# A change to a kernel

A Trainium2 kernel in raw Bass. Each change is traced through the code before it is run; then its result is given, and at the end why.

## The inputs

From the reference program:

~~~python
kernel_name = 'mk_sandwich_d1_jaxref_r8_205f3d'
~~~

The reference program's inputs, by name, type and shape:

~~~text
L0_attn_x: float32 [2, 1024, 128]
L0_attn_Wq: float32 [128, 128]
L0_attn_Wk: float32 [128, 128]
L0_attn_Wv: float32 [128, 256]
L0_attn_Wg: float32 [128, 256]
L0_attn_Wgk1: float32 [128, 16]
L0_attn_Wgk2: float32 [16, 128]
L0_attn_bgk2: float32 [128]
L0_attn_Wo: float32 [256, 128]
L0_attn_rms_w: float32 [64]
L0_ffn_wqkv: float32 [2, 128, 1536]
L0_ffn_q_scale: float32 [2, 64]
L0_ffn_k_scale: float32 [2, 64]
L0_ffn_wo: float32 [2, 512, 128]
L0_ffn_ln_g: float32 [2, 128]
L0_ffn_ln_b: float32 [2, 128]
L0_ffn_w1: float32 [2, 128, 682]
L0_ffn_b1: float32 [2, 682]
L0_ffn_w2: float32 [2, 341, 128]
L0_ffn_b2: float32 [2, 128]
~~~

## The kernel

This version passes the check below. Parts that the changes do not touch are left out, as marked.

~~~python
from contextlib import ExitStack
import concourse.bass as bass
from concourse import mybir
F32 = mybir.dt.float32
BF16 = mybir.dt.bfloat16
U32 = mybir.dt.uint32
ALU = mybir.AluOpType
ACT = mybir.ActivationFunctionType
AX = mybir.AxisListType
P = 128
EPS = 1e-5
LN2 = 0.6931471805599453
def wait(engine, semaphore, count):
    if isinstance(count, int) and count <= 0:
        return
    engine.wait_ge(semaphore, count)
def build_program(nc, x, Wq, Wk, Wv, Wg, Wgk1, Wgk2, bgk2, Wo, rms_w,
# ... lines 18 to 21 left out
    NT = B * TILES_PER_BATCH
# ... lines 23 to 28 left out
    DEPTH, _, QKV = wqkv.shape
# ... lines 30 to 34 left out
    HID = w2.shape[1]
    NJ = (HID + P - 1) // P
    ROWS = [min(P, HID - j * P) for j in range(NJ)]
    GROUP = 4
    assert B == 2 and D == P and 2 * CH == P and 2 * W == P
    ctx = ExitStack()
    with ctx:
        def sb(name, cols, dt=F32):
            return ctx.enter_context(nc.sbuf_tensor(name, [P, cols], dt))
# ... lines 44 to 57 left out
        scales = sb("scales", DEPTH * 2 * DH)
        wqk_sb = sb("wqk_sb", 2 * P)
        wvg_sb = sb("wvg_sb", 2 * GV)
        wgk1_sb = sb("wgk1_sb", RANK)
        wgk1_t = sb("wgk1_t", P)
# ... lines 63 to 71 stand in the diff
        wqkv_sb = sb("wqkv_sb", DEPTH * QKV)
        wo_sb = sb("wo_sb", DEPTH * PAIRS * D)
        w1_sb = sb("w1_sb", DEPTH * 2 * HID)
        w2_sb = sb("w2_sb", DEPTH * NJ * D)
        def b1_col(l, half, j):
            at = B1_AT + (l * 2 + half) * NJ + j
# ... lines 78 to 81 left out
        stream = [(ping, pong)[l % 2] for l in range(DEPTH + 1)]
# ... lines 83 to 86 left out
        hid = sb("hid", 2 * NJ * GROUP * P)
        gelu = sb("gelu", 2 * GROUP * P)
        PW, VW = B * P, B * GV
        a_t, v_sb = hid[:, 0:2 * VW], hid[:, NJ * GROUP * P:NJ * GROUP * P + 2 * VW]
# ... lines 91 to 139 left out
        mv_z = sb("mv_z", 2)
        ln_z = sb("ln_z", 1)
        rstd_z = sb("rstd_z", 1)
        zn = sb("zn", 2 * P)
        st_o = sb("st_o", NT * 6)
        mv_o = sb("mv_o", NT * 2)
        ln_o = sb("ln_o", NT)
        rstd_o = sb("rstd_o", NT)
        shift_o = sb("shift_o", NT)
        ON_ACT = 6
        xo, res = x_in, stream[DEPTH - 1]
        d = sems("d_ident d_const d_masks d_x0 d_x1 d_x2 d_low d_qk d_vg d_out_w d_gcols d_rms d_qkv d_cols d_scales d_tab d_ffn d_half d_out")
        s = sems(
# ... lines 153 to 157 left out
            "osq_ready oss_ready oln_ready or_ready og1_ready og2_ready ogt_done ogt_ready y_done y_stats y_aggr "
            "y_ln y_rstd yn_ready x1_ready f_stats f_aggr f_ln f_rstd xf_ready "
# ... lines 160 to 166 stand in the diff
            at = (n % B) * (T + 1) + (n // B) * P
            return h_t[:, at:at + P]
        block = ctx.enter_context(nc.Block())
        def iterate(engine, step, first=-2, end=NT + 2, before={}):
            for k in range(first, end):
                if k in before:
                    before[k]()
                step(k, k % 2)
        def staged(fn, k, parity, lag, *args):
# ... lines 176 to 178 left out
            fn(n, (parity + lag) % 2, *args)
        def paired(fn, k, lag):
            if 0 <= k + lag < NP:
                fn(k + lag, (k + lag) % 2)
# ... lines 183 to 189 left out
        def both(first, lo, hi):
            return psum[:, first * 512:(first + 2) * 512].rearrange("p (i x) -> p i x", i=2)[:, :, lo:hi]
# ... lines 192 to 198 stand in the diff
            return min(count, most) if isinstance(count, int) else count
        @block.sync
        def _(sp):
# ... lines 202 to 220 left out
            for l in range(DEPTH):
# ... lines 222 to 226 left out
            sp.dma_start(wqkv_sb[:, :].rearrange("p (l n) -> p l n", l=DEPTH),
                         wqkv.rearrange("l k n -> k l n")).then_inc(d["d_qkv"], 16)
            sp.dma_start(wo_sb[:, :].rearrange("p (l c n) -> p l c n", l=DEPTH, c=PAIRS),
                         wo.rearrange("l (c p) n -> p l c n", p=P)).then_inc(d["d_qkv"], 16)
            sp.dma_start(w1_sb[:, :].rearrange("p (l n) -> p l n", l=DEPTH),
                         w1.rearrange("l k n -> k l n")).then_inc(d["d_ffn"], 16)
            w2v = w2_sb[:, :].rearrange("p (l c n) -> p l c n", l=DEPTH, c=NJ)
            for l in range(DEPTH):
                sp.dma_start(w2v[:, l, 0:NJ - 1, :],
                             w2[l, 0:(NJ - 1) * P, :].rearrange("(c p) n -> p c n", p=P)).then_inc(d["d_ffn"], 16)
                sp.dma_start(w2v[0:ROWS[-1], l, NJ - 1, :], w2[l, (NJ - 1) * P:HID, :]).then_inc(d["d_ffn"], 16)
                sp.dma_start(w2v[ROWS[-1]:ROWS[-1] + 1, l, NJ - 1, :], b2[l:l + 1, :]).then_inc(d["d_ffn"], 16)
            with nc.allow_non_contiguous_dma(reason="per-partition columns of the small vectors"):
                sp.dma_start(columns[:, 4:4 + DEPTH], ln_g.rearrange("l p -> p l")).then_inc(d["d_cols"], 16)
                sp.dma_start(columns[:, 4 + DEPTH:4 + 2 * DEPTH],
                               ln_b.rearrange("l p -> p l")).then_inc(d["d_cols"], 16)
                for l in range(DEPTH):
                    for half in range(2):
                        at = B1_AT + (l * 2 + half) * NJ
                        sp.dma_start(columns[:, at:at + NJ - 1],
                                       b1[l, half * HID:half * HID + (NJ - 1) * P].rearrange("(j p) -> p j", p=P)
                                       ).then_inc(d["d_cols"], 16)
                        sp.dma_start(columns[0:ROWS[-1], at + NJ - 1:at + NJ],
                                       b1[l, half * HID + (NJ - 1) * P:(half + 1) * HID].rearrange("(p a) -> p a", a=1)
                                       ).then_inc(d["d_cols"], 16)
            for l in range(DEPTH):
                for n in range(NT):
                    N = NT * l + n
                    at = (n % 4) * D
                    sp.wait_ge(s["mid_ready"], N + 1)
                    wait(sp, s["zn_ready"], N - 3)
# ... lines 258 to 264 left out
            for g in range(NG - 1):
                sp.wait_ge(s["res_ready"], g + 1)
                for b in range(B):
                    t0 = g * GROUP // B
                    sp.dma_start(out[b, t0 * P:(t0 + GROUP // B) * P, :].rearrange("(t p) d -> p t d", p=P),
                                 ov[:, g * GROUP + b:(g + 1) * GROUP:B, :]).then_inc(d["d_out"], 16)
# ... lines 271 to 275 left out
            sp.wait_ge(d["d_out"], 16 * (B * (NG - 1) + 2))
        @block.gpsimd
        def _(pool):
# ... lines 279 to 298 left out
            def first_cos_table():
                pool.wait_ge(d["d_tab"], 2 * 16)
                pool.wait_ge(d["d_scales"], 2 * DEPTH * 16)
# ... lines 302 to 316 left out
            def decayed(o, u, par, c):
                pool.tensor_tensor(o.rearrange("p (b v) -> p b v", b=B), u[:, :].rearrange("p (b v) -> p b v", b=B),
                                   dlast[:, par * 2 * B + c:(par + 1) * 2 * B:2].unsqueeze(2).to_broadcast([P, B, GDV]),
                                   ALU.mult).then_inc(s[("s1_ready", "s0_ready")[c]], 1)
# ... lines 321 to 331 left out
            def gate_values(t, par):
# ... lines 333 to 335 left out
                pool.tensor_tensor(gate[:, c], gate_in[:, c], gate_sig[:, :], ALU.mult).then_inc(s["gate_ready"], 1)
            def gate_o(t, par):
# ... lines 338 to 341 left out
                pool.tensor_tensor(og2[:, c], og1[:, :], gate[:, c], ALU.mult).then_inc(s["og2_ready"], 1)
# ... lines 343 to 346 left out
            def normalise_f(t, par):
                wait(pool, s["f_rstd"], t + 1)
                for b in range(B):
                    at = par * B + b
                    ins = pool.tensor_scalar(tile_of(stream[0], t * B + b), tile_of(x_attn, t * B + b),
                                             mv_f[:, 2 * at:2 * at + 1], rstd_f[:, at:at + 1], ALU.subtract, ALU.mult)
# ... lines 353 to 363 left out
            iterate(pool, gla_step, first=-3, end=NP, before={4: first_cos_table, 6: lambda: sin_table(0)})
            normalise_f(NP - 2, NP % 2)
            for l in range(DEPTH):
                base = NT * l
                def rotate_add(n, par):
                    N = base + n
                    wait(pool, s["rot_ready"], N + 1)
                    wait(pool, s["qkt_done"], N - 1)
                    wait(pool, s["vup_ready"], base + max(n - 1, 0))
                    a, b, o = (t.rearrange("p (h e r) -> p h e r", e=2, r=DH // 2) for t in
                               (rot1[:, :], rot2[:, :], qr[:, par * 2 * INNER:(par + 1) * 2 * INNER]))
                    pool.tensor_tensor(o, a, b[:, :, ::-1, :], ALU.add).then_inc(s["add_ready"], 1)
                def scale_qk(n, par):
# ... lines 377 to 379 left out
                    wait(pool, s["vup_ready"], base + max(n - 1, 0))
                    a = qr[:, par * 2 * INNER:(par + 1) * 2 * INNER].rearrange("p (h e) -> p h e", e=DH)
                    pool.tensor_tensor(a, a, inv[:, :].unsqueeze(2).to_broadcast([P, 2 * AH, DH]), ALU.mult
                                       ).then_inc(s["qr_ready"], 1)
                def mix_values(n, par):
# ... lines 385 to 388 left out
                    pool.tensor_scalar(v_mix[0:W, (n % 4) * W_:(n % 4 + 1) * W_], v_cur[0:W, par * W_:(par + 1) * W_],
                                       1.0, 0.0, ALU.mult, ALU.add).then_inc(s["vlow_ready"], 1)
                def keep_values(n, par):
# ... lines 392 to 397 left out
                    pool.tensor_scalar(v_mix[W:P, at:at + W_], v_cur[W:P, par * W_:(par + 1) * W_], 1.0, 0.0, ALU.mult, ALU.add
                                       ).then_inc(s["vup_ready"], 1)
# ... lines 400 to 403 left out
                    staged(rotate_add, k, par, 2)
                step(-2, 0)
# ... lines 406 to 417 stand in the diff
                pool.wait_ge(s["xo_ready"], min(2 * (g + 1), ON_ACT // 2))
                wait(pool, s["xo_act_ready"], (g + 1) * GROUP - ON_ACT)
                pool.tensor_tensor(res[:, c], xo[:, c], x_attn[:, c], ALU.add).then_inc(s["res_ready"], 1)
        @block.tensor
        def _(pe):
# ... lines 423 to 531 left out
            def transpose_o(t, par):
                wait(pe, s["og2_ready"], t + 1)
                for i in range(2 * B):
                    ins = pe.transpose(bank[6 + i // 2][:, HC + i % 2 * P:HC + (i % 2 + 1) * P],
                                       og2[:, par * VW + i * P:par * VW + (i + 1) * P], ident)
                ins.then_inc(s["ogt_done"], 1)
# ... lines 538 to 563 left out
            iterate(pe, gla_step, first=-3, end=NP)
            gla_transpose_o, gla_project_out = transpose_o, project_out
# ... lines 566 to 572 stand in the diff
                    ins = mm(bank[block_banks(b)[half]][0:ROWS[j], :], w1_sb[:, at:at + ROWS[j]],
                             z_t[:, g * FB:(g + 1) * FB])
                ins.then_inc(s["h1_done"], 1)
            def hidden_products(m, g, half):
# ... lines 577 to 583 stand in the diff
                    o = bank[product_bank(g, half)][:, i * P:(i + 1) * P]
                    for j in range(NJ):
                        K = P if j < NJ - 1 else ROWS[j] + 1
                        at = ((G % 2) * NJ + j) * FB + i * P
# ... lines 588 to 603 stand in the diff
                base = NT * l
                wl = wqkv_sb[:, l * QKV:(l + 1) * QKV]
                def free_bank(n, gla, ffn, left=0):
                    if isinstance(n, int) and n == 0:
                        for name in gla if l == 0 else ():
                            pe.wait_ge(s[name], NP)
                        if l:
                            a_layer = {"hid_ready": NG * NJ, "ffn_ready": 2 * NG}[ffn]
                            pe.wait_ge(s[ffn], a_layer * l - left)
                def transpose_in(n, par):
                    N = base + n
                    free_bank(n, ("xnt_ready", "kabs_ready", "gmin_ready"), "hid_ready", NG * NJ - 4)
# ... lines 616 to 621 stand in the diff
                    wait(pe, s["z_ready"], N - 6)
                    pe.transpose(p_mix[:, 0:P], tile_of(stream[l], n), ident).then_inc(s["xtr_done"], 1)
                def project_qk(n, par):
                    N = base + n
                    wait(pe, s["ht_ready"], N + 1)
# ... lines 627 to 633 stand in the diff
                    N = base + n
                    free_bank(n, ("v_ready", "gin_ready"), "ffn_ready")
                    wait(pe, s["ht_ready"], N + 1)
                    wait(pe, s["vcur_ready"], N)
                    wait(pe, s["ot_ready"], N - 1)
                    mm(p_vo[:, :], h_cols(n), wl[:, 2 * INNER:3 * INNER]).then_inc(s["v_done"], 1)
                def transpose_qk(n, par):
                    N = base + n
                    free_bank(n, ("atm_ready", "kdtok_ready", "u1_ready"), "hid_ready")
                    wait(pe, s["qr_ready"], N + 1)
                    wait(pe, s["on_ready"], N - 1)
# ... lines 645 to 648 left out
                def scores(n, par):
# ... lines 650 to 654 left out
                    wait(pe, s["pt0_ready"], N)
                    wait(pe, s["pt1_ready"], N)
# ... lines 657 to 687 left out
                def weigh_values(n, par):
                    N = base + n
                    wait(pe, s["qkt_ready"], capped(N + 2, base + NT))
                    wait(pe, s["vcur_ready"], N + 1)
                    wait(pe, s["vlow_ready"], N + 1)
                    wait(pe, s["vup_ready"], base + max(n - 1, 0))
                    for a in range(2):
                        wait(pe, s[("pt0_ready", "pt1_ready")[a]], N + 1)
# ... lines 696 to 702 left out
                def transpose_o(n, par):
                    N = base + n
                    wait(pe, s["on_ready"], N + 1)
                    wait(pe, s["vcur_ready"], capped(N + 2, base + NT))
                    wait(pe, s["ot_ready"], N)
                    for c in range(PAIRS):
                        ins = pe.transpose(p_vo[:, c * P:(c + 1) * P], o_n[:, c * P:(c + 1) * P], ident)
                    ins.then_inc(s["ot_done"], 1)
                def project_o(n, par):
                    N = base + n
                    wait(pe, s["ot_ready"], N + 1)
                    wait(pe, s["ht_ready"], capped(N + 5, base + NT))
                    wait(pe, s["z_ready"], N - 2)
                    wait(pe, s["mid_ready"], N)
                    for c in range(PAIRS):
                        ins = mm(p_mix[:, P:2 * P], o_t[:, c * P:(c + 1) * P], wo_sb[:, (l * PAIRS + c) * D:(l * PAIRS + c + 1) * D],
                                 start=(c == 0), stop=(c == PAIRS - 1))
                    ins.then_inc(s["wo_done"], 1)
                def transpose_z(n, par):
                    N = base + n
                    wait(pe, s["zn_ready"], N + 1)
                    wait(pe, s["mid_ready"], capped(N + 3, base + NT))
                    wait(pe, s["ht_ready"], capped(N + 7, base + NT))
                    wait(pe, s["z_ready"], N)
                    pe.transpose(p_mix[:, 3 * P:4 * P], zn[:, par * P:(par + 1) * P], ident).then_inc(s["zt_done"], 1)
                def attn_step(k, par):
                    staged(scores, k, par, 0)
# ... lines 730 to 733 left out
                    staged(project_o, k, par, -1)
                    staged(transpose_probs, k, par, 0)
# ... lines 736 to 754 stand in the diff
                        pe.wait_ge(d["d_qkv"], 32)
                        pe.wait_ge(s["yn_ready"], NP - 1)
                    transpose_in(0, 0)
                def enter_on():
# ... lines 759 to 772 stand in the diff
            act.dma_start(wqk_sb[:, P:2 * P], Wk).then_inc(d["d_qk"], 16)
            act.dma_start(wvg_sb[:, 0:GV], Wv).then_inc(d["d_vg"], 16)
            act.dma_start(wvg_sb[:, GV:2 * GV], Wg).then_inc(d["d_vg"], 16)
            act.preload_act_table_set("natural_log_exp_and_others")
# ... lines 777 to 855 left out
            def copy_o_t(t, par):
                wait(act, s["ogt_done"], t + 1)
                wait(act, s["y_done"], t - 1)
                act.activation(og_t[:, par * VW:(par + 1) * VW].rearrange("p (i x) -> p i x", i=2), both(6, HC, 512), ACT.Copy).then_inc(s["ogt_ready"], 1)
# ... lines 860 to 881 left out
            def gla_step(k, par):
# ... lines 883 to 887 left out
                paired(copy_o_t, k, -1)
# ... lines 889 to 902 left out
                paired(copy_xn_t, k, 2)
                paired(copy_v, k, 1)
# ... lines 905 to 922 stand in the diff
                base = NT * l
                def copy_h_t(n, par):
                    N = base + n
                    at = (n % B) * (T + 1) + (n // B) * P
                    wait(act, s["xtr_done"], N + 1)
                    if n == 0:
                        wait(act, s["v_done"], base)
                        wait(act, s["qk_done"], base)
                    act.activation(h_t[0:D // 2, at:at + P], p_mix[0:D // 2, 0:P], ACT.Copy)
                    act.activation(h_t[D // 2:P, at + 1:at + 1 + P], p_mix[D // 2:P, 0:P], ACT.Copy
                                   ).then_inc(s["ht_ready"], 1)
                def squares(n, par):
                    N = base + n
                    wait(act, s["rot_ready"], N + 1)
                    wait(act, s["ss_ready"], N)
                    act.activation(sq[:, :], p_qk[:, :], ACT.Square).then_inc(s["sq_ready"], 1)
# ... lines 939 to 959 left out
                def copy_probs_t(n, par):
                    N = base + n
                    wait(act, s["pv_done"], N)
                    for a in range(2):
                        wait(act, s[("pt0_done", "pt1_done")[a]], N + 1)
                        act.activation(probs_t[:, a * 512:(a + 1) * 512], p_sc[:, a * 512:(a + 1) * 512], ACT.Copy
                                       ).then_inc(s[("pt0_ready", "pt1_ready")[a]], 1)
                def copy_o_t(n, par):
                    N = base + n
                    wait(act, s["ot_done"], N + 1)
                    wait(act, s["wo_done"], N)
                    act.activation(o_t[:, :], p_vo[:, :], ACT.Copy).then_inc(s["ot_ready"], 1)
                def copy_v_cur(n, par):
# ... lines 973 to 976 left out
                    wait(act, s["vup_ready"], N - 1)
# ... lines 978 to 980 left out
                def ln_of_z(n, par):
                    N = base + n
                    wait(act, s["z_aggr"], N + 1)
                    act.activation(ln_z[:, :], mv_z[:, 1:2], ACT.Ln, bias=eps_col).then_inc(s["z_ln"], 1)
                def rstd_of_z(n, par):
                    N = base + n
                    wait(act, s["z_ln"], N + 1)
                    wait(act, s["zn_ready"], N)
                    act.activation(rstd_z[:, :], ln_z[:, :], ACT.Exp, scale=-0.5).then_inc(s["z_rstd"], 1)
                def copy_z_t(n, par):
                    N = base + n
                    wait(act, s["zt_done"], N + 1)
                    act.activation(z_t[:, bass.ds(n * P, P)], p_mix[:, 3 * P:4 * P], ACT.Identity,
                                   bias=lnb_col[l], scale=lng_col[l]).then_inc(s["z_ready"], 1)
                def attn_step(k, par):
                    staged(ln_of_squares, k, par, 1)
                    staged(inverse_norms, k, par, 1)
                    staged(copy_o_t, k, par, -1)
                    if k + 3 > 1:
                        staged(copy_h_t, k, par, 3)
# ... lines 1001 to 1003 left out
                    staged(rstd_of_z, k, par, -2)
                    staged(copy_qk_t, k, par, 1)
                    staged(copy_probs_t, k, par, 0)
# ... lines 1007 to 1022 stand in the diff
                act.activation(ln_o[:, n0:n1], mv_o[:, 2 * n0 + 1:2 * n1:2], ACT.Ln, bias=eps_col
                               ).then_inc(s["lno_ready"], 1)
                act.wait_ge(s["lno_ready"], i + 1)
                act.activation(rstd_o[:, n0:n1], ln_o[:, n0:n1], ACT.Exp, scale=-0.5).then_inc(s["rstdo_ready"], 1)
                if i == 0:
                    act.wait_ge(s["shifto_ready"], 1)
                    for n in range(ON_ACT, NT - GROUP):
                        act.activation(tile_of(xo, n), tile_of(stream[DEPTH], n), ACT.Identity,
                                       bias=shift_o[:, n:n + 1], scale=rstd_o[:, n:n + 1]
                                       ).then_inc(s["xo_act_ready"], 1)
        @block.vector
# ... lines 1034 to 1039 stand in the diff
            def stats(buf, st, t, par):
                for b in range(B):
# ... lines 1042 to 1058 left out
            def decay_min(t, par):
# ... lines 1060 to 1064 left out
                dve.tensor_scalar(gk_min[:, :], b_xg, bgk2_col, 0.0, ALU.add, ALU.min
                                  ).then_inc(s["gmin_ready"], 1)
            def decay_cumulate(t, par):
# ... lines 1068 to 1072 left out
                dve.tensor_tensor_scan(cum[:, :], keep, logsig[:, :], 0.0, ALU.mult, ALU.add
                                       ).then_inc(s["cum_ready"], 1)
            def decay_k(t, par):
# ... lines 1076 to 1079 left out
                dve.tensor_tensor(kd[:, par * PW:(par + 1) * PW], b_qk[:, PW:2 * PW], dec_k[:, :], ALU.mult
                                  ).then_inc(s["kd_ready"], 1)
            def decay_q(t, par):
# ... lines 1083 to 1085 left out
                dve.scalar_tensor_tensor(out=qg[:, par * PW:(par + 1) * PW], in0=b_qk[:, 0:PW], scalar=float(GDK) ** -0.5,
                                         in1=dec_q[:, :], op0=ALU.mult, op1=ALU.mult).then_inc(s["qg_ready"], 1)
# ... lines 1088 to 1122 left out
            def scale_o(t, par):
                wait(dve, s["or_ready"], t + 1)
                wait(dve, s["og2_ready"], t)
                dve.tensor_tensor(og1[:, :].rearrange("p (g i v) -> p i g v", i=2, v=GDV),
                                  both(6, 0, HC).rearrange("p i (g v) -> p i g v", v=GDV),
                                  o_r[:, :].rearrange("p (i g) -> p i g", i=2).unsqueeze(3)
                                  .to_broadcast([P, 2, B * GH // 2, GDV]), ALU.mult).then_inc(s["og1_ready"], 1)
# ... lines 1130 to 1137 left out
            def normalise_y(t, par):
                wait(dve, s["y_rstd"], t + 1)
                wait(dve, s["x1_ready"], t - 1)
                for b in range(B):
                    at = par * B + b
                    ins = dve.tensor_scalar(yn[:, at * P:(at + 1) * P], y_cols(t)[:, b * D:(b + 1) * D], mv_y[:, 2 * at:2 * at + 1],
                                            rstd_y[:, at:at + 1], ALU.subtract, ALU.mult)
# ... lines 1145 to 1181 left out
            iterate(dve, gla_step, first=-3, end=NP, before={-2: copy_gate_weights, NP - 1: cast_consts})
            def add_ffn(m, g, half):
                G = m * NG + g
                n0 = g * GROUP + 2 * half
                dve.wait_ge(s["h2_done"], 2 * G + half + 1)
                dve.tensor_tensor(stream[m + 1][:, n0 * D:(n0 + 2) * D],
                                  bank[product_bank(g, half)][:, half * 2 * D:(half + 1) * 2 * D],
                                  middle[:, (n0 + 2) * D:(n0 + 4) * D], ALU.add).then_inc(s["ffn_ready"], 1)
                if m == DEPTH - 1:
                    dve.wait_ge(s["ffn_ready"], 2 * G + half + 1)
                    for n in (n0, n0 + 1):
                        dve.bn_stats(st_o[:, 6 * n:6 * n + 6], tile_of(stream[m + 1], n)).then_inc(s["sto_ready"], 1)
                    for n in (n0, n0 + 1):
                        dve.wait_ge(s["sto_ready"], n + 1)
                        dve.bn_aggr(mv_o[:, 2 * n:2 * n + 2], st_o[:, 6 * n:6 * n + 6]).then_inc(s["mvo_ready"], 1)
            def normalise_out(n):
                dve.wait_ge(s["rstdo_ready"], 1 if n < NT - GROUP else 2 + (n - (NT - GROUP)) // 2)
                for m in (n, n + 1):
# ... lines 1200 to 1208 stand in the diff
                            wait(dve, s["h2_done"], 2 * (m * NG + g - 1))
                        at = (((m * NG + g) % 2) * NJ + j) * FB
                        dve.scalar_tensor_tensor(out=hid[0:ROWS[j], at:at + FB],
                                                 in0=bank[block_banks(g * NJ + j)[0]][0:ROWS[j], :], scalar=b1_col(m, 0, j),
                                                 in1=gelu[0:ROWS[j], (i % 2) * FB:(i % 2 + 1) * FB],
# ... lines 1214 to 1234 stand in the diff
                base = NT * l
                def rotate(n, par):
                    N = base + n
                    if n == 0:
                        dve.wait_ge(s["table_ready"], l + 1)
                    wait(dve, s["qk_done"], N + 1)
                    wait(dve, s["add_ready"], N)
                    x = p_qk[:, :].rearrange("p (i h e) -> p i h e", i=2, e=DH)
                    for table, o in ((cos_t, rot1), (sin_t, rot2)):
                        tab = table[:, (n // B) * 2 * DH:(n // B + 1) * 2 * DH].rearrange("p (i e) -> p i e", i=2)
                        ins = dve.tensor_tensor(o[:, :].rearrange("p (i h e) -> p i h e", i=2, e=DH), x,
                                                tab.unsqueeze(2).to_broadcast([P, 2, AH, DH]), ALU.mult)
                    ins.then_inc(s["rot_ready"], 1)
                def sum_squares(n, par):
                    N = base + n
                    wait(dve, s["sq_ready"], N + 1)
                    wait(dve, s["ssc_ready"], N)
                    dve.tensor_reduce(ss[:, :], sq[:, :].rearrange("p (h e) -> p h e", e=DH), AX.X, ALU.add
                                      ).then_inc(s["ss_ready"], 1)
                def bound_squares(n, par):
                    N = base + n
                    wait(dve, s["ss_ready"], N + 1)
                    wait(dve, s["ssl_ready"], N)
                    dve.tensor_scalar(ssc[:, :], ss[:, :], 1e-24, None, ALU.max).then_inc(s["ssc_ready"], 1)
# ... lines 1259 to 1266 left out
                def subtract_max(n, par, a):
# ... lines 1268 to 1270 left out
                    dve.tensor_tensor(heads_of(probs, a, par * AH * P), heads_of(p_sc, a),
                                      neg_max[:, a * PAIRS:(a + 1) * PAIRS].unsqueeze(2).to_broadcast([P, PAIRS, P]), ALU.add
# ... lines 1273 to 1276 left out
                def row_reciprocals(n, par):
                    N = base + n
                    wait(dve, s["pv_done"], N + 1)
                    wait(dve, s["on_ready"], N)
                    dve.reciprocal(row_rec[:, :].rearrange("p (a c e) -> p a c e", a=2, e=1), weighed(DH, 1)
                                   ).then_inc(s["rec_ready"], 1)
                def normalise_o(n, par):
                    N = base + n
                    wait(dve, s["rec_ready"], N + 1)
                    wait(dve, s["ot_done"], N)
                    dve.tensor_tensor(o_n[:, :].rearrange("p (c a e) -> p a c e", a=2, e=DH), weighed(0, DH),
                                      row_rec[:, :].rearrange("p (a c) -> p a c", a=2).unsqueeze(3)
                                      .to_broadcast([P, 2, PAIRS, DH]), ALU.mult).then_inc(s["on_ready"], 1)
                def add_attention(n, par):
                    N = base + n
                    wait(dve, s["wo_done"], N + 1)
                    dve.tensor_tensor(middle[:, bass.ds((n + 2) * D, D)], p_mix[:, P:2 * P], tile_of(stream[l], n),
                                      ALU.add).then_inc(s["mid_ready"], 1)
                def stats_z(n, par):
                    N = base + n
                    wait(dve, d["d_half"], 48 * (N + 1))
                    wait(dve, s["z_aggr"], N)
                    dve.bn_stats(st_z[:, :], hcat[:, n % 4 * P:(n % 4 + 1) * P]).then_inc(s["z_stats"], 1)
                def aggregate_z(n, par):
                    N = base + n
                    wait(dve, s["z_stats"], N + 1)
                    wait(dve, s["zn_ready"], N)
                    dve.bn_aggr(mv_z[:, :], st_z[:, :]).then_inc(s["z_aggr"], 1)
                def normalise_z(n, par):
                    N = base + n
                    wait(dve, s["z_rstd"], N + 1)
                    wait(dve, s["zt_done"], N - 1)
                    dve.tensor_scalar(zn[:, par * P:(par + 1) * P], hcat[:, n % 4 * P:(n % 4 + 1) * P], mv_z[:, 0:1],
                                      rstd_z[:, :], ALU.subtract, ALU.mult).then_inc(s["zn_ready"], 1)
                def attn_step(k, par):
                    staged(row_reciprocals, k, par, -1)
                    staged(normalise_o, k, par, -1)
# ... lines 1314 to 1317 left out
                    staged(stats_z, k, par, -2)
                    staged(aggregate_z, k, par, -2)
                    staged(rotate, k, par, 2)
                    staged(normalise_z, k, par, -2)
# ... lines 1322 to 1336 stand in the diff
                c = slice(n * D, (n + 2) * D)
                dve.tensor_tensor(res[:, c], xo[:, c], x_attn[:, c], ALU.add).then_inc(s["last_res_ready"], 1)
# ... lines 1339 to 1353 left out
def rotary_tables(n, dh, window, qk_scale):
    import numpy as np
    half = np.arange(0, dh, 2, dtype=np.float32)
    freq = (np.float32(1.0) / np.power(np.float32(10000.0), half / np.float32(dh))).astype(np.float32)
# ... lines 1358 to 1360 left out
    base = ((half + np.float32(0.4 * dh)) / np.float32(1.4 * dh)).astype(np.float64)
# ... lines 1362 to 1389 left out
~~~

## The check

Each version is built for the chip and then run in the instruction-level simulator with its race detector on. The run must end, and the outputs must be finite and agree with the reference within bounds. A version can fail by a data race, a semaphore race, a deadlock, NaN or inf, wrong values, a read of memory that it has not written, or a refusal by the build. The simulator fills memory that was never written with NaN and refuses most reads of bytes that still belong to an earlier tile.

## Change 1, to the kernel above

~~~diff
--- before.py
+++ after.py
@@ -63,9 +63,11 @@
         wgk2_sb = sb("wgk2_sb", P)
         wgk_sb = sb("wgk_sb", P)
         wout_sb = sb("wout_sb", 2 * D)
+        rstd_half = sb("rstd_half", 1)
         columns = sb("columns", 4 + 2 * DEPTH + DEPTH * 2 * NJ)
         bgk2_col, rms_col = columns[:, 0:1], columns[:, 1:2]
         eps_col, norm_bias_col = columns[:, 2:3], columns[:, 3:4]
+        half_power = rstd_half[:, :]
         lng_col = [columns[:, 4 + l:5 + l] for l in range(DEPTH)]
         lnb_col = [columns[:, 4 + DEPTH + l:5 + DEPTH + l] for l in range(DEPTH)]
         B1_AT = 4 + 2 * DEPTH
@@ -160,7 +162,7 @@
             "table_ready cos_ready xtr_done ht_ready qk_done rot_ready sq_ready ss_ready ssc_ready ssl_ready inv_ready "
             "add_ready qr_ready qkt_done qkt_ready v_done vcur_ready vlow_ready vup_ready sc_done max_ready sub_ready "
             "p_ready pt0_done pt1_done pt0_ready pt1_ready pv_done rec_ready on_ready ot_done ot_ready wo_done mid_ready "
-            "z_stats z_aggr z_ln z_rstd zn_ready zt_done z_ready "
+            "z_stats z_aggr z_ln z_rstd half_ready zn_ready zt_done z_ready "
             "h1_done gelu_ready hid_ready h2_done ffn_ready sto_ready mvo_ready "
             "lno_ready rstdo_ready shifto_ready xo_ready xo_act_ready res_ready last_res_ready")
         def h_cols(n):
@@ -192,7 +194,7 @@
         NG, FB = NT // GROUP, GROUP * P
         LAST = NT - 1
         def block_banks(i):
-            return ((1, 2), (6, 7), (4, 5), (0, 3))[i] if i < 4 else ((6, 7), (4, 5))[i % 2]
+            return ((1, 2), (6, 7), (4, 5), (1, 2))[i] if i < 4 else ((6, 7), (4, 5))[i % 2]
         def product_bank(g, half):
             return 7 if (g, half) == (NG - 1, 1) else 3
         def capped(count, most):
@@ -406,12 +408,20 @@
                 if l == 0:
                     add_y(NP - 1, (NP - 1) % 2)
                     normalise_f(NP - 1, (NP - 1) % 2)
+                def rstd_of_z(n):
+                    N = base + n
+                    wait(pool, s["z_ln"], N + 1)
+                    wait(pool, s["zn_ready"], N)
+                    pool.tensor_tensor(rstd_z[:, :], ln_z[:, :], half_power, ALU.pow).then_inc(s["z_rstd"], 1)
                 iterate(pool, step, first=-1, end=NT)
                 if l + 1 < DEPTH:
                     pool.wait_ge(s["rot_ready"], base + NT)
                     pool.wait_ge(s["vup_ready"], base + NT)
                     cos_table(l + 1)
                     sin_table(l + 1)
+                pool.wait_ge(s["half_ready"], 1)
+                for n in (NT - 2, NT - 1):
+                    rstd_of_z(n)
             pool.wait_ge(s["vup_ready"], DEPTH * NT)
             for g in range(NT // GROUP - 1):
                 c = slice(g * GROUP * D, (g + 1) * GROUP * D)
@@ -566,7 +576,9 @@
             def hidden_block(m, g, j):
                 i = (m * NG + g) * NJ + j
                 b = g * NJ + j
-                if b > 3:
+                if j == 0:
+                    pe.wait_ge(s["z_ready"], NT * m + (g + 1) * GROUP)
+                if b >= 3:
                     pe.wait_ge(s["hid_ready"], i - 1 if b > 5 else i - 2)
                 for half in (1, 0):
                     at = m * 2 * HID + half * HID + j * P
@@ -577,7 +589,7 @@
                 G = m * NG + g
                 pe.wait_ge(s["hid_ready"], (G + 1) * NJ)
                 if (g, half) == (0, 0):
-                    pe.wait_ge(s["hid_ready"], (G + 1) * NJ + 1)
+                    pe.wait_ge(s["ot_ready"], NT * (m + 1))
                 elif product_bank(g, half) == product_bank(0, 0):
                     wait(pe, s["ffn_ready"], 2 * G + half)
                 for i in (2 * half, 2 * half + 1):
@@ -588,16 +600,15 @@
                         ins = mm(o, hid[0:K, at:at + P], w2_sb[0:K, (m * NJ + j) * D:(m * NJ + j + 1) * D],
                                  start=(j == 0), stop=(j == NJ - 1))
                 ins.then_inc(s["h2_done"], 1)
-            def feed_forward(m, *first_tile):
-                pe.wait_ge(s["z_ready"], NT * (m + 1))
-                for g in range(NG):
+            def feed_forward(m, groups, beside):
+                for g in groups:
                     for j in range(NJ):
-                        if g == NG - 2 and j > 0 and first_tile:
-                            first_tile[j - 1]()
-                        if g > 0:
-                            hidden_block(m, g, j)
+                        for fn in beside.get((g, j), ()):
+                            fn()
+                        hidden_block(m, g, j)
                         if g > 0 and j > 0:
                             hidden_products(m, g - 1, j - 1)
+            def last_products(m):
                 hidden_products(m, NG - 1, 0)
                 hidden_products(m, NG - 1, 1)
             for l in range(DEPTH):
@@ -616,6 +627,8 @@
                     if l == 0:
                         pe.wait_ge(s["xf_ready"], n // B + 1)
                     elif n in (0, 2, GROUP):
+                        if n == 0:
+                            pe.wait_ge(s["z_ready"], base)
                         pe.wait_ge(s["ffn_ready"], 2 * NG * (l - 1) + {0: 1, 2: 2, GROUP: 2 * NG}[n])
                     wait(pe, s["ht_ready"], N)
                     wait(pe, s["mid_ready"], N - 4)
@@ -627,7 +640,7 @@
                     wait(pe, s["sq_ready"], N)
                     wait(pe, s["rot_ready"], N)
                     free_bank(n, ("qg_ready", "kd_ready", "v_ready", "gin_ready"), "hid_ready",
-                              NG * NJ - 1)
+                              NG * NJ - 4)
                     mm(p_qk[:, 0:INNER], h_cols(n), wl[:, 0:INNER])
                     mm(p_qk[:, INNER:2 * INNER], h_cols(n), wl[:, INNER:2 * INNER]).then_inc(s["qk_done"], 1)
                 def project_v(n, par):
@@ -736,19 +749,24 @@
                     staged(project_v, k, par, 1)
                     staged(transpose_z, k, par, -3)
                     staged(weigh_values, k, par, 0)
-                def early_blocks():
-                    if l == 0:
-                        pe.wait_ge(d["d_ffn"], 16 * 7)
-                    pe.wait_ge(s["z_ready"], base + GROUP)
-                    pe.wait_ge(s["rot_ready"], base + NT)
-                    pe.wait_ge(s["sq_ready"], base + NT)
-                    hidden_block(l, 0, 0)
-                    pe.wait_ge(s["pt0_ready"], base + NT)
-                    pe.wait_ge(s["pt1_ready"], base + NT)
-                    hidden_block(l, 0, 1)
-                def last_early_block():
-                    pe.wait_ge(s["on_ready"], base + NT)
-                    hidden_block(l, 0, 2)
+                def drain():
+                    last = NT - 1
+                    def first_block():
+                        transpose_z(last - 2, (last - 2) % 2)
+                        if l == 0:
+                            pe.wait_ge(d["d_ffn"], 16 * 7)
+                        pe.wait_ge(s["rot_ready"], base + NT)
+                        pe.wait_ge(s["sq_ready"], base + NT)
+                    def second_block():
+                        transpose_o(last, last % 2)
+                        pe.wait_ge(s["pt0_ready"], base + NT)
+                        pe.wait_ge(s["pt1_ready"], base + NT)
+                    def third_block():
+                        project_o(last, last % 2)
+                        pe.wait_ge(s["on_ready"], base + NT)
+                    feed_forward(l, (0, 1), {(0, 0): (first_block,), (0, 1): (second_block,), (0, 2): (third_block,),
+                                             (1, 0): (lambda: transpose_z(last - 1, (last - 1) % 2),),
+                                             (1, 2): (lambda: transpose_z(last, last % 2),)})
                 def enter():
                     if l == 0:
                         pe.wait_ge(s["zero_pool"], 1)
@@ -759,14 +777,17 @@
                     project_qk(0, 0)
                     transpose_in(1, 1)
                 if l:
-                    feed_forward(l - 1, enter, enter_on)
+                    feed_forward(l - 1, range(2, NG), {(NG - 2, 1): (enter,), (NG - 2, 2): (enter_on,)})
+                    last_products(l - 1)
                 else:
                     enter()
                     enter_on()
                     gla_transpose_o(NP - 1, (NP - 1) % 2)
                     gla_project_out(NP - 1, (NP - 1) % 2)
-                iterate(pe, attn_step, first=-1, end=NT + 3, before={NT: early_blocks, NT + 1: last_early_block})
-            feed_forward(DEPTH - 1)
+                iterate(pe, attn_step, first=-1, end=NT)
+                drain()
+            feed_forward(DEPTH - 1, range(2, NG), {})
+            last_products(DEPTH - 1)
         @block.scalar
         def _(act):
             act.dma_start(wqk_sb[:, 0:P], Wq).then_inc(d["d_qk"], 16)
@@ -905,18 +926,17 @@
             act.wait_ge(s["col_consts"], 2)
             iterate(act, gla_step, first=-3, end=NP, before={0: scale_out_weights})
             gla_o_t = copy_o_t
-            def feed_forward(m, *first_tile):
-                for g in range(NG):
+            def feed_forward(m, groups, beside):
+                for g in groups:
                     for j in range(NJ):
-                        if first_tile and (g, j) in ((NG - 2, 1), (NG - 1, 0), (NG - 1, 2)):
-                            first_tile[{(NG - 2, 1): 0, (NG - 1, 0): 1, (NG - 1, 2): 2}[g, j]]()
+                        for fn in beside.get((g, j), ()):
+                            fn()
                         i = (m * NG + g) * NJ + j
                         act.wait_ge(s["h1_done"], i + 1)
                         wait(act, s["hid_ready"], i - 1)
                         act.activation(gelu[0:ROWS[j], (i % 2) * FB:(i % 2 + 1) * FB],
                                        bank[block_banks(g * NJ + j)[1]][0:ROWS[j], :], ACT.Gelu, bias=b1_col(m, 1, j)
                                        ).then_inc(s["gelu_ready"], 1)
-                act.preload_act_table_set("natural_log_exp_and_others")
             act.wait_ge(s["zero_pool"], 1)
             act.wait_ge(d["d_cols"], 10 * 16)
             for l in range(DEPTH):
@@ -1007,16 +1027,27 @@
                     staged(squares, k, par, 2)
                     staged(copy_v_cur, k, par, 1)
                     staged(copy_z_t, k, par, -3)
+                def drain():
+                    last = NT - 1
+                    copy_z_t(last - 2, (last - 2) % 2)
+                    act.preload_act_table_set("gelu_and_others")
+                    feed_forward(l, (0, 1), {(0, 1): (lambda: copy_o_t(last, last % 2),),
+                                             (1, 0): (lambda: copy_z_t(last - 1, (last - 1) % 2),),
+                                             (1, 2): (lambda: copy_z_t(last, last % 2),)})
                 if l:
-                    feed_forward(l - 1, lambda: copy_h_t(0, 0), lambda: copy_h_t(1, 1), lambda: squares(0, 0))
+                    feed_forward(l - 1, range(2, NG), {(NG - 2, 1): (lambda: copy_h_t(0, 0),), (NG - 1, 0): (lambda: copy_h_t(1, 1),),
+                                                       (NG - 1, 2): (lambda: squares(0, 0),)})
+                    act.preload_act_table_set("natural_log_exp_and_others")
                 else:
                     last = NP - 1
                     for stage, n in ((copy_h_t, 0), (gla_o_t, last), (ln_of_f, last - 1), (rstd_of_f, last - 1),
                                      (copy_h_t, 1), (ln_of_y, last), (rstd_of_y, last),
                                      (squares, 0), (ln_of_f, last), (rstd_of_f, last)):
                         stage(n, n % 2)
-                iterate(act, attn_step, first=-1, end=NT + 4)
-            feed_forward(DEPTH - 1)
+                iterate(act, attn_step, first=-1, end=NT)
+                drain()
+            feed_forward(DEPTH - 1, range(2, NG), {})
+            act.preload_act_table_set("natural_log_exp_and_others")
             bounds = [0] + list(range(NT - GROUP, NT + 1, 2))
             for i, (n0, n1) in enumerate(zip(bounds, bounds[1:])):
                 act.wait_ge(s["mvo_ready"], n1)
@@ -1034,6 +1065,7 @@
         def _(dve):
             dve.memset(eps_col, EPS).then_inc(s["col_consts"], 1)
             dve.memset(norm_bias_col, 15 * LN2).then_inc(s["col_consts"], 1)
+            dve.memset(half_power, -0.5).then_inc(s["half_ready"], 1)
             dve.memset(state[:, 0:B * GDV], 0.0).then_inc(s["zero_state"], 1)
             dve.memset(a_t, 0.0).then_inc(s["zero_scores"], 1)
             b_xg, b_qk, b_vg = bank[0][:, 0:PW], bank[1], psum[:, 1024:2048]
@@ -1200,9 +1232,11 @@
                     ins = dve.tensor_scalar(tile_of(xo, m), tile_of(stream[DEPTH], m), mv_o[:, 2 * m:2 * m + 1],
                                             rstd_o[:, m:m + 1], ALU.subtract, ALU.mult)
                 ins.then_inc(s["xo_ready"], 1)
-            def feed_forward(m, *first_tile):
-                for g in range(NG):
+            def feed_forward(m, groups, beside):
+                for g in groups:
                     for j in range(NJ):
+                        for fn in beside.get((g, j), ()):
+                            fn()
                         i = (m * NG + g) * NJ + j
                         dve.wait_ge(s["gelu_ready"], i + 1)
                         if j == 0:
@@ -1214,21 +1248,13 @@
                                                  op0=ALU.add, op1=ALU.mult).then_inc(s["hid_ready"], 1)
                         if g and j > 0:
                             add_ffn(m, g - 1, j - 1)
-                    if first_tile and g == NG - 2:
-                        for stage in first_tile[0]:
-                            stage(0, 0)
-                if m == DEPTH - 1:
-                    dve.wait_ge(s["rstdo_ready"], 1)
-                    dve.scalar_tensor_tensor(out=shift_o[:, 0:NT - GROUP], in0=mv_o[:, 0:2 * (NT - GROUP):2], scalar=-1.0,
-                                             in1=rstd_o[:, 0:NT - GROUP], op0=ALU.mult, op1=ALU.mult
-                                             ).then_inc(s["shifto_ready"], 1)
-                    for n in range(0, ON_ACT, 2):
-                        normalise_out(n)
-                for half in range(2):
-                    for stage in first_tile[half + 1:half + 2]:
-                        for fn in stage:
-                            fn(0, 0)
-                    add_ffn(m, NG - 1, half)
+            def out_of_first_groups():
+                dve.wait_ge(s["rstdo_ready"], 1)
+                dve.scalar_tensor_tensor(out=shift_o[:, 0:NT - GROUP], in0=mv_o[:, 0:2 * (NT - GROUP):2], scalar=-1.0,
+                                         in1=rstd_o[:, 0:NT - GROUP], op0=ALU.mult, op1=ALU.mult
+                                         ).then_inc(s["shifto_ready"], 1)
+                for n in range(0, ON_ACT, 2):
+                    normalise_out(n)
             dve.wait_ge(d["d_cols"], 10 * 16)
             dve.wait_ge(s["zero_pool"], 1)
             for l in range(DEPTH):
@@ -1322,15 +1348,38 @@
                     staged(add_attention, k, par, -1)
                     staged(sum_squares, k, par, 2)
                     staged(bound_squares, k, par, 2)
+                def variance_z(n, par):
+                    N = base + n
+                    wait(dve, s["z_aggr"], N + 1)
+                    wait(dve, s["z_rstd"], N)
+                    dve.tensor_scalar(ln_z[:, :], mv_z[:, 1:2], EPS, None, ALU.add).then_inc(s["z_ln"], 1)
+                def normalised(n):
+                    for stage in (stats_z, aggregate_z, variance_z, normalise_z):
+                        stage(n, n % 2)
+                def drain():
+                    last = NT - 1
+                    def last_outputs():
+                        row_reciprocals(last, last % 2)
+                        normalise_o(last, last % 2)
+                    feed_forward(l, (0, 1), {(0, 0): (last_outputs,), (0, 1): (lambda: normalised(last - 1),),
+                                             (0, 2): (lambda: add_attention(last, last % 2),), (1, 1): (lambda: normalised(last),)})
                 if l:
-                    feed_forward(l - 1, (rotate,), (sum_squares, bound_squares), ())
+                    feed_forward(l - 1, range(2, NG), {(NG - 1, 0): (lambda: rotate(0, 0),)})
+                    sum_squares(0, 0)
+                    bound_squares(0, 0)
+                    add_ffn(l - 1, NG - 1, 0)
+                    add_ffn(l - 1, NG - 1, 1)
                 else:
                     last = NP - 1
                     for stage, n in ((stats_y, last), (aggregate_y, last), (rotate, 0), (normalise_y, last),
                                      (sum_squares, 0), (bound_squares, 0), (stats_f, last), (aggregate_f, last)):
                         stage(n, n % 2)
-                iterate(dve, attn_step, first=-1, end=NT + 3)
-            feed_forward(DEPTH - 1)
+                iterate(dve, attn_step, first=-1, end=NT)
+                drain()
+            feed_forward(DEPTH - 1, range(2, NG), {})
+            out_of_first_groups()
+            add_ffn(DEPTH - 1, NG - 1, 0)
+            add_ffn(DEPTH - 1, NG - 1, 1)
             for n in range(NT - GROUP, NT, 2):
                 normalise_out(n)
                 dve.wait_ge(s["xo_ready"], (ON_ACT + n - (NT - GROUP)) // 2 + 1)
~~~

### Trace

1. The hunks in order.
 - Buffers: `rstd_half` (one fp32 column), viewed as `half_power`.
 - Semaphores: `half_ready` is added.
 - Banks: `block_banks(3)` goes from (0, 3) to (1, 2).
 - Pool: a new `rstd_of_z(n)` for tiles NT-2 and NT-1 of each layer (writes `rstd_z`, reads `ln_z`, increments `z_rstd`).
 - PE: `hidden_block` waits on `z_ready` per group and on `hid_ready` from b = 3; `hidden_products` at (0, 0) waits `ot_ready`; `feed_forward` takes groups and a `beside` table; `last_products` is split off; `transpose_in` gains `z_ready >= base`; `project_qk` gets a margin of NG * NJ - 4.
 - PE: `drain()` replaces the early blocks, and the attention loop ends at NT instead of NT + 3.
 - ACT: the same split, with a `drain()`, moved table preloads, and a loop end of NT instead of NT + 4.
 - DVE: a memset of `half_power`, `variance_z`, `normalised`, `drain()`, `out_of_first_groups`, and a loop end of NT instead of NT + 3.

2. `half_power`: who writes it before Pool reads it? `dve.memset(half_power, -0.5).then_inc(s["half_ready"], 1)` is the only writer, and `pool.wait_ge(s["half_ready"], 1)` stands before the first `rstd_of_z`. The three operands are [P, 1] fp32 in SBUF, so the rule that GpSimd cannot touch PSUM is respected.

3. `z_ln` and `z_rstd` each have two incrementing engines now. Can a wait be met by the wrong one? ACT covers tiles up to NT-3 (`rstd_of_z` has lag -2 and the last k is NT-1). For tile NT-2, `variance_z` on DVE waits `z_rstd >= N`, so all of ACT's increments have landed. Pool waits `z_ln >= N + 1`, and `normalise_z` waits `z_rstd >= N + 1`. In the next layer, ACT's `ln_of_z` waits `z_aggr >= N + 1`, which comes after DVE's `zn_ready` wait in `aggregate_z`. The increments form a chain. `ln_z` is rewritten only after `z_rstd >= N`, which covers its last reader.

4. Block banks, with NJ = 3 (the `beside` tables use j = 0..2, and `add_ffn` takes j - 1 as a half). Block 0 is on (1, 2), 1 on (6, 7), 2 on (4, 5), 3 on (1, 2), 4 on (6, 7), 5 on (4, 5). Block 3 waits `hid_ready >= i - 2`, which is one block done in this layer: block 0, the previous user of (1, 2). Block 4 waits for two and block 5 for three. From b = 6 the count i - 1 covers block b - 2. Since `hid_ready` follows the gelu of the same block, both banks of a pair are free by then.

5. The product bank is 3 at (0, 0). It waits `ot_ready >= NT * (m + 1)`, which is the count after ACT has copied `p_vo` for the last tile. If `p_vo` is bank 3, as the old layout suggests, the reader is covered; the declaration of `p_vo` is left out.

6. The attention loop on PE now ends with k = NT - 1. Which tiles are left? `project_o` has lag -1, so it has reached tile NT-2. `transpose_z` has lag -3, so it has reached NT-4. The lag of `transpose_o` is left out; the drain runs it for tile NT-1. DVE's `add_attention` has lag -1 and has reached NT-2. At this point `mid_ready` can rise to base + NT - 1 and no further, until `add_attention(last)` runs.

7. PE enters `drain()`. In `feed_forward(l, (0, 1), ...)`, the first trip is g = 0, j = 0, and `first_block` runs first: `transpose_z(last - 2, (last - 2) % 2)`. Here n = NT - 3 and N = base + NT - 3. What are its waits?
 - `wait(pe, s["zn_ready"], N + 1)`: tile NT-3 normalised. DVE does that at k = NT - 1, lag -2, so it is reachable.
 - `wait(pe, s["mid_ready"], capped(N + 3, base + NT))`: N + 3 = base + NT, and `capped` returns min(base + NT, base + NT) = base + NT.
 The second wait wants the count that only `add_attention(NT - 1)` brings.

8. Can that count arrive while PE stands there? `add_attention(last)` on DVE waits `wo_done >= N + 1` = base + NT. That increment comes from `project_o(last)`, which PE issues in `third_block`, under the key (0, 2). PE's first block is (0, 0), so `project_o(last)` lies behind the blocked wait in the same queue. `wo_done` stays at base + NT - 1.

9. Is the arithmetic the same in an ordinary trip? At step k, `staged(project_o, k, par, -1)` comes before `staged(transpose_z, k, par, -3)`. With n = k - 3 the wait is for base + k, the count that follows tile k - 1, whose projection was issued just before in the same step. At k = NT - 1 it is tile NT-4 waiting for base + NT - 1, satisfied by `add_attention(NT - 2)`. The old loop ran k = NT with `project_o(NT - 1)` before `transpose_z(NT - 3)`. The drain turns that order round, while the wait stays.

10. Could another increment of `mid_ready` save it? The printed one is in `add_attention`, one per tile. SP's `sp.wait_ge(s["mid_ready"], N + 1)` and PE's `wait(pe, s["mid_ready"], N)` count on exactly one per tile. The cap does not lower the value, since it equals base + NT.

11. What do the others do? DVE runs `last_outputs`, then waits `gelu_ready` for block 0, which needs `h1_done`, which PE never reaches. ACT's `copy_z_t(last - 2)` waits `zt_done >= base + NT - 2`, never given. Pool waits for `z_ln` of tile NT-2, which DVE's (0, 1) would give after block 0. Every engine ends up behind PE.

12. The remaining places, briefly. `transpose_in` at n = 0 waits `z_ready >= base`, which would cover bank 0's last ACT reader. `z_t` columns would be rewritten only after `zt_done` from a later PE instruction, and the Trainium skill's page on TensorE states that matmuls complete in program order. No earlier fault shows: all of these lie beyond the first drain or close.

13. Weighing: the stop in step 7 is met on every schedule in layer 0, as soon as the loop ends. No data race or semaphore race was found ahead of it. The forecast is a deadlock, with PE waiting for `mid_ready` to reach base + NT inside `transpose_z(NT - 3)` while the `project_o(NT - 1)` that leads to it is queued behind.

Verdict before the run: it deadlocks (chance of passing: 3 in 100).

### Result

The version deadlocked.

~~~text
DeadlockException: Deadlock detected!
simulate(): machine quiescent with 9 timeline(s) still parked — deadlock:
  Core 0: DVE waits for ACT, ACT waits for PE, PE waits for DVE.
  Core 0: DVE is stuck at I-8167 (TensorScalarPtr, kernel.py:1245): gelu_ready (Sem231) is 0 and must be >= 1. ACT I-6367 (Activation, kernel.py:937) would add 1, but comes 2 instructions after I-6364, where ACT is stuck; 23 more instructions would add to it.
  Core 0: ACT is stuck at I-6364 (Activation, kernel.py:1013): zt_done (Sem228) is 13 and must be >= 14. PE I-3472 (Matmult, kernel.py:740) would add 1, but comes 1 instruction after I-3471, where PE is stuck; 18 more instructions would add to it.
  Core 0: PE is stuck at I-3471 (EventSemaphore, just before kernel.py:740): mid_ready (Sem221) is 15 and must be >= 16. DVE I-8183 (TensorTensor, kernel.py:1319) would add 1, but comes 10 instructions after I-8167, where DVE is stuck; 16 more instructions would add to it.
  Core 0: PL is stuck at I-713 (EventSemaphore, just before kernel.py:415): z_ln (Sem224) is 14 and must be >= 15. ACT I-6513 (Activation, kernel.py:1004) would add 1, but comes 93 instructions after I-6364, where ACT is stuck; 17 more instructions would add to it.
  Core 0: SP is stuck at I-164 (EventSemaphore, just before kernel.py:260): mid_ready (Sem221) is 15 and must be >= 16. DVE 
~~~

## Trying a fix

Steps 7 to 9 found this fault: PE is stuck just before `transpose_z`, with `mid_ready` 15 where 16 is asked. DVE, ACT and Pool stand behind it. The call for tile NT-3 needs the count of its new place, base + NT - 1; the later two still need base + NT.

~~~diff
--- before.py
+++ after.py
@@ -735,5 +735,5 @@
                     N = base + n
                     wait(pe, s["zn_ready"], N + 1)
-                    wait(pe, s["mid_ready"], capped(N + 3, base + NT))
+                    wait(pe, s["mid_ready"], capped(N + 3, base + NT - 1 if n < NT - 2 else base + NT))
                     wait(pe, s["ht_ready"], capped(N + 7, base + NT))
                     wait(pe, s["z_ready"], N)
~~~

Before `project_o(NT - 1)` is issued, `add_attention` reads only tiles up to NT-2 from `p_mix`, so base + NT - 1 covers every pending reader on DVE and is reachable. `project_o` then follows ACT's copy of z through `ot_ready`. Traced on, the drain's blocks, copies and `normalised` calls reach their counts. The risk is a second fault in left-out buffer aliases or banks, now that group 0 runs beside the last attention tile; passing is likelier. Chance of passing: 77 in 100.

The patched version failed with a data race.

~~~text
RaceCondition: Serialization hazard (Pool instruction with Q7 core 0 reading SBUF partitions 64-79 then Pool instruction with Q7 core 4 reading SBUF partitions 64-79): the earlier instruction is Pool instruction #225 and engine Pool is only synchronized with Pool instructions through #224 when the current instruction issues; two Q7 cores both reading, or both writing, the same 16 SBUF partitions at the same time can corrupt data and hang the Pool engine (seen on trn2 hardware). Make the Pool engine wait for the earlier instruction's completion before it issues the current one.
Earlier instruction:
[cut]
~~~

### A second try, on top of the first

The deadlock is gone; another fault of change 1 that it hid now shows. Pool instruction #225 has Q7 core 0 reading partitions 64-79, and the next has core 4 reading them, with Pool synchronised only through #224. Cores are counted from an operand's start partition. `keep_values` starts at `W`, 64, so its core 0 is there; `rstd_of_z` covers all 128 partitions. The message is cut before the names, so the pairing is likely. Below the last layer, `pool.wait_ge(s["vup_ready"], base + NT)` separates them. In the last layer that branch is skipped and `DEPTH * NT` is awaited only after `rstd_of_z`, which change 1 put in front. A repair can supply the `vup_ready` wait before the first `rstd_of_z` in every layer.

~~~diff
--- before.py
+++ after.py
@@ -420,4 +420,5 @@
                     cos_table(l + 1)
                     sin_table(l + 1)
+                pool.wait_ge(s["vup_ready"], base + NT)
                 pool.wait_ge(s["half_ready"], 1)
                 for n in (NT - 2, NT - 1):
~~~

`keep_values` of tile NT-1 brings the awaited count and stands earlier in Pool's queue, so no new deadlock arises. Both `rstd_of_z` calls and the closing additions cover the same full range. In the next layer `keep_values` follows `z_rstd` through `zn_ready`, `z_ready`, the hidden blocks and `vcur_ready`. The remaining risk is another hidden race at the end, in left-out lines; the two short closes after this point look covered. Chance of passing: 83 in 100.

The patched version passed the check.

The pass confirms both repairs under this check: tile 13's lower count and the `vup_ready` wait ahead of `rstd_of_z`; the version was not run on a chip. Both cure, and the overlap of the drain is kept. Below the last layer the new Pool wait repeats one already made, and the later `DEPTH * NT` wait is now redundant. The first edit alone met the race; the second was not run without the first. The pairing with `keep_values` stays an inference, because the message is cut before the names and parts of Pool's code are left out.

## Why change 1 failed

Two rules decide. The first comes from the code: a wait must not stand ahead of its own cause in one in-order stream. The passing kernel kept the same `mid_ready` wait, but its loop ran k = 16, where `project_o(15)` precedes `transpose_z(13)`. The semaphore waits are in the program, so a chip would hang too (not run).

The second concerns Pool. Queue order does not hold one Q7 core back until another has finished its share of an earlier instruction, as the Trainium skill's page "GPSIMD Engine Reference" states. Cores are counted from the operand's start partition, so a half-height operand and a full-height one can put two cores on the same 16 partitions, both reading or both writing, a hazard that is real on trn2. Before the change, in the last layer, `pool.wait_ge(s["vup_ready"], DEPTH * NT)` stood between the last `keep_values` and the next full-height Pool instruction; the new calls slipped in ahead of it.

The trace in hindsight. The forecast of a deadlock was right; steps 7 and 8 decided it, and both hold. Step 5 rests on the left-out declaration of `p_vo`, and step 12's "bank 0's last ACT reader" on that of `p_mix`.

The trace missed a second fault: step 2 checked the writer of `half_power` and the PSUM rule for the new Pool instructions, but not which partitions the Pool instruction in front of them covers. The deadlock hid it.

One access was not examined in the trace: with `transpose_z(13)` moved ahead, `project_o(15)` waits for `z_ready` 13 and not 14, so ACT's copy of tile 13 is ordered against PE's write into `p_mix` only indirectly, by `ot_ready` 16, whose `copy_o_t(15)` follows that copy in ACT's queue. The patched version passed with that order, so it suffices for the check. The same pass reports no fault in the banks and semaphore chains of steps 3 to 5.

To carry over. When a drain reorders the last trips of a software-pipelined loop, recompute each moved stage's capped wait with its tile number, and check that the instruction leading to that count is not issued later on the same engine. Recheck too the waits that assumed the old order on a shared PSUM tile. For elementwise Pool instructions such as those here, different starts with ranges that share no partitions do not meet this hazard.
